# A change to a kernel

A Trainium2 kernel in raw Bass. Each change is traced through the code before it is run; then its result is given, and at the end why.

## The kernel

This version passes the check below. Parts that the changes do not touch are left out, as marked.

~~~python
from contextlib import ExitStack
import numpy as np
import concourse.bass as bass
from concourse import mybir
F32 = mybir.dt.float32
F32R = mybir.dt.float32r
I32 = mybir.dt.int32
ACT = mybir.ActivationFunctionType
ALU = mybir.AluOpType
AX_X = mybir.AxisListType.X
B, S, D = 16, 128, 128
E, F = 8, 512
NE = E + 1
FC = F // 128
SLOTS = NE * FC
TB = 4
NT = B // TB
N = TB * S
H, DH = 16, 8
SCALE = float(np.float32(1.0) / np.sqrt(DH).astype(np.float32))
LANGS, RANK = 4, 16
NEG = -1.0e30
GI, GJ = 4, 4
# ... lines 24 to 27 left out
HALVES = 2
# ... lines 29 to 33 left out
for _f in range(NT):
    if _f < 2:
        FIRST_AUX.append((("bias", "setup")[_f], 0, 0))
    if _f:
# ... lines 38 to 43 stand in the diff
LATER_SLOT = {3: 0, 5: 1, 9: 2, 11: 3, 13: 4}
ACT_SLOT = {7: 1, 10: 2}
SPLIT_SLOT = 8
def build(nc, a, out):
    with ExitStack() as ctx:
        def sb(name, shape, dt=F32):
            return ctx.enter_context(nc.sbuf_tensor(name, shape, dt))
        def sem(name):
            return ctx.enter_context(nc.semaphore(name))
        def dram(name, shape):
            return nc.dram_tensor(name, shape, F32, kind="Internal").ap()
        q_rows = dram("q_rows", (ROW_MASK, GI, B * S))
        k_rows = dram("k_rows", (ROW_MASK + 1, GI, B * S))
        mask_row = dram("mask_row", (B, S))
# ... lines 58 to 65 stand in the diff
        one_minus = sb("one_minus", [128, B])
        gates = sb("gates", [128, NE, B])
# ... lines 68 to 76 stand in the diff
        lora_b_nat = sb("lora_b_nat", [128, LANGS, RANK])
        lora_a_t = sb("lora_a_t", [128, 64])
        lora_b_t = sb("lora_b_t", [64, D])
        embed = sb("embed", [LANGS, D])
        lang_i = sb("lang_i", [64, B], I32)
        lang_f = sb("lang_f", [64, B])
        lang_of = sb("lang_of", [64, 2])
        lang_sel = sb("lang_sel", [64, B])
        lang_one = sb("lang_one", [LANGS, B])
        len_i = sb("len_i", [B, 1], I32)
        len_f = sb("len_f", [B, 1])
# ... lines 88 to 93 stand in the diff
        x1_lo = sb("x1_lo", [128, NT, N], F32R)
        act_p = [sb(f"act_p{n}", [128, N]) for n in range(3)]
        act_hi = [sb(f"act_hi{n}", [128, N], F32R) for n in range(3)]
        act_lo = [sb(f"act_lo{n}", [128, N], F32R) for n in range(3)]
        xg = sb("xg", [128, TB, S])
        xg_hi = [sb(f"xg_hi{n}", [128, N], F32R) for n in range(3)]
        xg_lo = [sb(f"xg_lo{n}", [128, N], F32R) for n in range(3)]
        x_in = sb("x_in", [128, TB, D])
        side_in = sb("side_in", [128, TB, D])
        lap_zy = sb("lap_zy", [128, TB, S])
        dif_a = sb("dif_a", [128, TB, D])
# ... lines 105 to 112 left out
        b_diag = stage[:, 0:2 * D].rearrange("p (k d) -> p k d", k=2)
        b_cols = stage[:, 2 * D:4 * D].rearrange("p (k d) -> p k d", k=2)
        b_sum = stage[:, 4 * D:5 * D]
        x3_t = side_in
        x3_stage = lap_zy
        low_sel = dif_a[0:64]
        one_sel = dif_b[0:LANGS]
        v_stage = stage[:, 0:TB * H * VW].rearrange("p (b h w) -> p b h w", b=TB, h=H)
        phase1 = ExitStack()
        def sb1(name, shape, dt=F32):
            return phase1.enter_context(nc.sbuf_tensor(name, shape, dt))
# ... lines 124 to 127 left out
        def sb2(name, shape, dt=F32):
            return phase2.enter_context(nc.sbuf_tensor(name, shape, dt))
# ... lines 130 to 134 left out
        for tiles, constant in ((k_blocks, 0.0), (q_plain, 1.0), (q_blocks, 0.0), (k_plain, 1.0)):
            for tile in tiles:
                end += int(np.prod(tile.shape[1:]))
# ... lines 138 to 140 left out
        neg_max = [sb2(f"neg_max{n}", [128, 2, H]) for n in range(2)]
        max_rows = [sb2(f"max_rows{n}", [2 * H, S]) for n in range(2)]
        self_arg = [sb2(f"self_arg{n}", [128, H]) for n in range(2)]
        self_exp = [sb2(f"self_exp{n}", [128, H]) for n in range(4)]
        probs_t = [sb2(f"probs_t{n}", [128, GJ, S]) for n in range(4)]
        v_prev = [sb2(f"v_prev{n}", [128, PAIR, H, VW]) for n in range(2)]
        v_self = [sb2(f"v_self{n}", [128, PAIR, H, DH]) for n in range(2)]
        x3_nat = [sb2(f"x3_nat{n}", [128, PAIR, D]) for n in range(2)]
        v_blocks = [sb2(f"v_blocks{n}", [128, GI * V_STEP]) for n in range(2)]
        pv_own = [sb2(f"pv_own{n}", [128, HALVES, S]) for n in range(2)]
        v_self_w = [sb2(f"v_self_w{n}", [128, H, DH]) for n in range(2)]
        denom = [sb2(f"denom{n}", [128, H]) for n in range(2)]
        rdenom = [sb2(f"rdenom{n}", [128, H]) for n in range(2)]
        numer = [sb2(f"numer{n}", [128, H, DH]) for n in range(2)]
        attn = [sb2(f"attn{n}", [128, H, DH]) for n in range(2)]
# ... lines 156 to 163 left out
        aux_ps = phase1p.enter_context(bank("aux_ps"))
        phase1p.close()
        s_ps = [ctx.enter_context(bank(f"s_ps{n}")) for n in range(2)]
        st_ps = [ctx.enter_context(bank(f"st_ps{n}")) for n in range(2)]
# ... lines 168 to 174 stand in the diff
        w_loaded = [sem(f"w_loaded{n}") for n in range(3)]
        w_hi_done, w_lo_done = sem("w_hi_done"), sem("w_lo_done")
        gate_loaded, gates_ready = sem("gate_loaded"), sem("gates_ready")
        self_summed = sem("self_summed")
# ... lines 179 to 182 left out
        dve_step = sem("dve_step")
        lap_ready = sem("lap_ready")
        dif_ready = sem("dif_ready")
        aux_written, aux_rounded, aux_drained = sem("aux_written"), sem("aux_rounded"), sem("aux_drained")
# ... lines 187 to 190 left out
        xg_made, xg_rounded, xg_ready = sem("xg_made"), sem("xg_rounded"), sem("xg_ready")
# ... lines 192 to 215 left out
        attn_done = sem("attn_done")
        attn_turned, attn_copied = sem("attn_turned"), sem("attn_copied")
        out_written, out_ready = sem("out_written"), sem("out_ready")
        out_stored = [sem(f"out_stored{n}") for n in range(2)]
# ... lines 220 to 227 stand in the diff
            e, k = divmod(w, 3)
            src = (a["L1_cond_" + "W" + "gud"[k]][e] if e < E else a["L1_cond_" + "S" + "gud"[k]])
            return src.rearrange("(c p) d -> p c d", p=128) if k == 2 else src
        def part_raw(w):
            t = w_raw[w % 3][:]
            return t.rearrange("p (c d) -> p c d", c=FC) if w % 3 == 2 else t
# ... lines 234 to 251 left out
        def wait(eng, semaphore, value):
            if not isinstance(value, int) or value > 0:
                eng.wait_ge(semaphore, value)
        block = ctx.enter_context(nc.Block())
        @block.sync
        def _(sp):
            def load_part(w):
                if w >= 3:
                    sp.wait_ge(w_lo_done, w - 2)
                sp.dma_start(part_raw(w), part_src(w)).then_inc(w_loaded[w % 3], 16)
# ... lines 262 to 265 left out
            def load_side(f):
                if f:
                    sp.wait_ge(aux_written, aux_of("side", f - 1) + 1)
                sp.dma_start(side_in[:], blockwise(a["fside_BxSxS_0"][TB * f:TB * f + TB])).then_inc(side_loaded, 16)
            def store_rows(dst, tok, places):
                of_place = dst[0:ROW_MASK].rearrange("(j s r) i n -> j s (r i) n", j=GJ, s=3)
# ... lines 272 to 275 left out
            def later_stores(t, n):
                sp.wait_ge(aux_drained, n + 3)
                store_rows(k_rows, bass.ds(t * N, N), K_SLOTS)
                sp.wait_ge(aux_drained, n + 4)
                sp.dma_start(blockwise(v_prev_d[bass.ds(t * TB, TB)]),
                             v_stage.rearrange("p b h w -> p b (h w)")).then_inc(later_stored, 16)
# ... lines 282 to 293 stand in the diff
                    kind, f, b = step
                    n = aux_of(*step)
                    if kind == "diffuse" and f + 1 < NT:
                        load_x(f + 1)
                    if kind == "query":
                        sp.wait_ge(aux_drained, n + 1)
# ... lines 300 to 302 left out
                    if kind == "natural":
                        sp.wait_ge(aux_drained, n + 1)
# ... lines 305 to 309 left out
            sp.dma_start(k_rows[ROW_MASK:], mask_row.rearrange("b s -> (b s)").unsqueeze(0).unsqueeze(0)
                         .to_broadcast([1, GI, B * S])).then_inc(later_stored, 16)
            with sp.Fori(1, NT) as t:
                later_stores(t - 1, (t - 1) * len(LATER_AUX) + N_FIRST)
            def load_blocks(dst, src, tok, semaphore):
                for j in range(GJ):
                    r = slice(3 * DH * j, 3 * DH * (j + 1))
                    sp.dma_start(dst[r, :, j].bitcast(F32), src[r, :, tok]).then_inc(semaphore, 16)
            def load_first(p, m):
                tok = bass.ds(p * PAIR * S, PAIR * S)
                load_blocks(k_blocks[m % 2], k_rows, tok, first_loaded[m % 2])
                sp.dma_start(k_blocks[m % 2][ROW_MASK:ROW_MASK + 1].rearrange("p i j n -> p (i j) n").bitcast(F32),
                             mask_row.rearrange("b s -> (b s)").unsqueeze(0).unsqueeze(0)[:, :, tok]
                             .to_broadcast([1, H, PAIR * S])).then_inc(first_loaded[m % 2], 16)
# ... lines 324 to 356 left out
            for m in range(2):
                sp.dma_start(q_blocks[m][ROW_MASK:ROW_MASK + 1].rearrange("p i j n -> p (i j) n").bitcast(F32),
                             k_plain[m][127:128, 0:1].bitcast(F32).to_broadcast([1, H, PAIR * S])).then_inc(ones_placed, 16)
# ... lines 360 to 378 left out
        def _(pe):
            mm, turn = nc.tensor.matmul, nc.tensor.transpose
            def three(dst, w_h, w_l, x_h, x_l, start=True, stop=True):
                mm(dst, w_h, x_h, start=start, stop=False)
                mm(dst, w_h, x_l, start=False, stop=False)
                return mm(dst, w_l, x_h, start=False, stop=stop)
            def diffuse(f):
                pe.wait_ge(dif_ready, f + 1)
# ... lines 387 to 393 stand in the diff
                n = aux_of(kind, f, b)
                pe.wait_ge(aux_drained, n)
                if kind == "diffuse":
                    diffuse(f)
                elif kind == "bias":
                    pe.wait_ge(cols_spread, 1)
# ... lines 400 to 412 stand in the diff
                        pe.wait_ge(proj_ready, 2)
                    three(aux_ps[:], w_qkv_h[:, 0], w_qkv_l[:, 0], in_hi[:], in_lo[:]).then_inc(aux_written, 1)
                else:
                    tok = slice(b * S, (b + 1) * S)
                    three(aux_ps[:, 0:3 * D], in_hi[:, tok], in_lo[:, tok], w_qkv_h[:].rearrange("p k d -> p (k d)"),
                          w_qkv_l[:].rearrange("p k d -> p (k d)")).then_inc(aux_written, 1)
            def later_step(m, t):
                pe.wait_ge(aux_drained, t * len(LATER_AUX) + N_FIRST + m)
                kind = LATER_AUX[m]
                if kind == "lora_a":
                    pe.wait_ge(acc_drained, t + 1)
                    last = mm(aux_ps[0:64, :], lora_a_t[:], x1[:, t].rearrange("p b s -> p (b s)"), start=True, stop=True)
                elif kind == "lora_b":
                    mm(aux_ps[:], lora_b_t[:], low_sel.rearrange("p b s -> p (b s)"), start=True, stop=False)
                    last = mm(aux_ps[:], embed[:], one_sel.rearrange("p b s -> p (b s)"), start=False, stop=True)
                elif kind == "key":
                    pe.wait_ge(in_lo_ready, t + 1)
                    last = three(aux_ps[:], w_qkv_h[:, 1], w_qkv_l[:, 1], in_hi[:], in_lo[:])
                elif kind == "value":
                    for b in range(TB):
                        tok = slice(b * S, (b + 1) * S)
# ... lines 434 to 440 stand in the diff
                chunk = slice(c * 128, (c + 1) * 128)
                if isinstance(t, int) and c == 0:
                    pe.wait_ge(w_lo_done, 3 * e + 1)
                wait(pe, silu_done, t * SLOTS + k - 2)
                three(g_ps[k % 3][:], w_hi[:, e, 0, chunk], w_lo[:, e, 0, chunk], x1_hi[:, t], x1_lo[:, t])\
                    .then_inc(g_written, 1)
            def up_product(t, k):
                e, c = divmod(k, FC)
                chunk = slice(c * 128, (c + 1) * 128)
                if c == 0:
                    if isinstance(t, int):
                        pe.wait_ge(w_lo_done, 3 * e + 2)
                    pe.wait_ge(xg_ready, t * NE + e + 1)
                wait(pe, prod_done, t * SLOTS + k - 2)
                three(u_ps[k % 3][:], w_hi[:, e, 1, chunk], w_lo[:, e, 1, chunk], xg_hi[e % 3][:], xg_lo[e % 3][:])\
                    .then_inc(u_written, 1)
            def down_product(t, k):
                e, c = divmod(k, FC)
# ... lines 459 to 461 left out
                if k == 0:
                    wait(pe, acc_drained, t)
                pe.wait_ge(act_lo_done, t * SLOTS + k + 1)
# ... lines 465 to 475 stand in the diff
                for step in first_at(k):
                    first_step(*step)
                if k >= 2:
                    down_product(0, k - 2)
            with pe.Fori(1, NT) as t:
                for k in range(SLOTS):
                    gate_product(t, k)
# ... lines 483 to 489 left out
            def half(n):
                return slice(n % 2 * S, (n % 2 + 1) * S)
            def scores(b, n, i):
                if i == 0:
                    pe.wait_ge(first_loaded[n // 2 % 2], loaded(b, n, 6))
                wait(pe, max_done, b * GI + i - 1)
                mm(s_ps[i % 2][:], q_plain[n // 2 % 2][0:ROW_MASK + 1, i, half(n)],
                   k_blocks[n // 2 % 2][0:ROW_MASK + 1, i, :, half(n)], start=True, stop=True).then_inc(s_written, 1)
# ... lines 498 to 504 stand in the diff
                    pe.wait_ge(second_loaded[n // 2 % 2], loaded(b, n, 5))
                    pe.wait_ge(max_placed[n % 2], placed(b, n))
                wait(pe, exp_done, b * GI + i - 1)
                mm(st_ps[i % 2][:], k_plain[n // 2 % 2][0:ROW_MAX + 2, i, half(n)],
                   q_blocks[n // 2 % 2][0:ROW_MAX + 2, i, :, half(n)], start=True, stop=True).then_inc(st_written, 1)
            def weigh(b, n, i):
# ... lines 511 to 516 left out
                mm(pv_ps[i // 2][:], v_blocks[n % 2][:, window:window + 128], probs_t[i][:].rearrange("p j s -> p (j s)"),
                   start=(i % 2 == 0), stop=(i % 2 == 1)).then_inc(pv_written, 1)
            def turn_pv(b, n):
                for taken in pv_taken:
# ... lines 521 to 531 stand in the diff
            def body(b, n, first=False, s_next=True, turn_next=True):
                if turn_next:
                    turn_max(b + 1, n + 1)
                for i in range(GI):
# ... lines 536 to 560 left out
            pe.wait_ge(aux_drained, LAST_STEP)
# ... lines 562 to 566 left out
            pe.wait_ge(aux_drained, LAST_STEP + 1)
            pe.wait_ge(ones_placed, 32)
            body(0, 0, first=True)
            pe.wait_ge(aux_drained, LAST_STEP + 3)
            body(1, 1)
            pe.wait_ge(aux_drained, LAST_STEP + 4)
# ... lines 573 to 577 left out
            weigh(B - 1, B - 1, GI - 1)
            turn_pv(B - 1, B - 1)
            turn_attn(B - 1, B - 1)
            project(B - 1, B - 1)
# ... lines 582 to 595 stand in the diff
            def first_step(kind, f, b):
                n = aux_of(kind, f, b)
                if kind in ("natural", "setup", "bias"):
                    return
                act.wait_ge(aux_written, n + 1)
                if kind == "diffuse":
                    activation(x1_hi[:, f], aux_ps[:], ACT.Identity)
                    activation(x1[:, f].rearrange("p b s -> p (b s)"), aux_ps[:], ACT.Identity).then_inc(aux_rounded, 1)
                elif kind == "side":
                    activation(in_hi[:], aux_ps[:], ACT.Identity).then_inc(aux_rounded, 1)
                else:
                    wait(act, rows_stored, 48 * f)
                    activation(rows_hi[:], aux_ps[:], ACT.Identity, bias=cols[:, 0:1]).then_inc(aux_rounded, 1)
            def later_step(m, t):
                n = t * len(LATER_AUX) + N_FIRST + m
                if LATER_AUX[m] == "lora_b":
                    act.wait_ge(aux_drained, n + 1)
                    activation(in_hi[:], x3_t[:].rearrange("p b s -> p (b s)"), ACT.Identity).then_inc(in_rounded, 1)
                elif LATER_AUX[m] == "key":
                    act.wait_ge(aux_written, n + 1)
                    act.wait_ge(rows_stored, t * 48 + 48 * NT)
                    activation(rows_hi[:], aux_ps[:], ACT.Identity, bias=cols[:, 1:2]).then_inc(aux_rounded, 1)
            def silu(t, k):
                wait(act, act_lo_done, t * SLOTS + k - 2)
                act.wait_ge(g_written, t * SLOTS + k + 1)
                activation(act_p[k % 3][:], g_ps[k % 3][:], ACT.Silu).then_inc(silu_done, 1)
# ... lines 622 to 625 left out
            def round_xg(t, e):
                wait(act, u_written, t * SLOTS + (e - 3) * FC + FC)
                act.wait_ge(xg_made, t * NE + e + 1)
                activation(xg_hi[e % 3][:], xg[:].rearrange("p b s -> p (b s)"), ACT.Identity).then_inc(xg_rounded, 1)
            split_part(0)
            split_part(1)
# ... lines 632 to 651 stand in the diff
                activation(w_qkv_h[:, 1:3], w_raw4[:, 1:3], ACT.Identity).then_inc(proj_hi, 1)
            for k in range(SLOTS):
                e, c = divmod(k, FC)
                for step in first_at(k - 1):
# ... lines 656 to 659 left out
                if e + 1 < NE and c < 3:
                    split_part(3 * (e + 1) + c)
# ... lines 662 to 665 left out
            with act.Fori(1, NT) as t:
                for k in range(SLOTS):
                    e, c = divmod(k, FC)
# ... lines 669 to 677 left out
            def copy_max(b, n):
# ... lines 679 to 681 left out
                activation(max_rows[n % 2][:], max_ps[0:2 * H, 0:S], ACT.Identity).then_inc(max_copied, 1)
# ... lines 683 to 689 left out
            def take_first(b, n):
                act.wait_ge(pv_written, b * GI + 2)
                wait(act, pv_turned, b - 1)
                for j in range(GJ):
                    rows = slice(32 * j, 32 * j + 32)
                    last = activation(pv_own[n % 2][rows, 0], pv_ps[0][rows, j * S:(j + 1) * S], ACT.Identity)
                last.then_inc(pv_taken[0], 1)
            def copy_attn(b, n):
                act.wait_ge(attn_turned, b + 1)
                activation(attn_t[n % 2][:], out_ps[:, 2 * D:3 * D], ACT.Identity).then_inc(attn_copied, 1)
# ... lines 700 to 723 left out
        def _(dve):
            tt, stt, ts = nc.vector.tensor_tensor, nc.vector.scalar_tensor_tensor, nc.vector.tensor_scalar
            steps = [0]
            def chain(ins):
                steps[0] += 1
                ins.then_inc(dve_step, 1)
                dve.wait_ge(dve_step, steps[0])
            def over_s(z):
                return z.unsqueeze(2).to_broadcast([z.shape[0], TB, S])
            def diffuse_ops(f):
                x = x_in
                z = z_all[:, :, TB * f:TB * f + TB]
                def ready():
                    dve.wait_ge(x_loaded, 16 * (f + 1))
# ... lines 738 to 749 stand in the diff
                ]
            def first_step(kind, f, b):
                n = aux_of(kind, f, b)
                if kind == "natural":
                    m = TB * f + b
                    dve.wait_ge(aux_written, n + 1)
# ... lines 756 to 762 stand in the diff
                    tt(b_sum, aux_ps[:, 0:D], bias_nat[:, 0], ALU.add).then_inc(bias_done, 1)
                    tt(bias_kp[:], aux_ps[:, 2 * D:3 * D], bias_nat[:, 1], ALU.add).then_inc(bias_done, 1)
                    dve.wait_ge(bias_done, 2)
# ... lines 766 to 773 stand in the diff
                if kind == "setup":
                    dve.wait_ge(aux_written, n + 1)
                    nc.vector.tensor_copy(lora_a_t[:], aux_ps[:, 0:64])
                    nc.vector.tensor_copy(lora_b_t[:], aux_ps[0:64, 128:256]).then_inc(aux_drained, 1)
                    return
                dve.wait_ge(aux_rounded, rounded_of(kind, f))
                if kind == "diffuse":
                    tt(x1_lo[:, f], aux_ps[:], x1_hi[:, f].bitcast(F32), ALU.subtract).then_inc(aux_drained, 1)
                elif kind == "side":
                    tt(in_lo[:], aux_ps[:], in_hi[:].bitcast(F32), ALU.subtract).then_inc(aux_drained, 1)
                else:
                    stt(rows_lo[:], aux_ps[:], cols[:, 0:1], rows_hi[:].bitcast(F32), ALU.add, ALU.subtract)\
                        .then_inc(aux_drained, 1)
            def sum_self(f, b):
                m = TB * f + b
                dve.wait_ge(prod_made, m + 1)
                nc.vector.tensor_reduce(self_score[:, m].rearrange("p (i j) -> p i j", i=GI),
                                        qk_prod[b % 2][:].rearrange("p (j r i) -> p i j r", i=GI, j=GJ),
                                        AX_X, ALU.add).then_inc(self_summed, 1)
            def later_step(m, t):
                n = t * len(LATER_AUX) + N_FIRST + m
                kind = LATER_AUX[m]
                flat = x3_t[:].rearrange("p b s -> p (b s)")
                if kind != "key":
                    dve.wait_ge(aux_written, n + 1)
                if kind == "lora_a":
                    nc.vector.tensor_copy(one_sel, over_s(lang_one[:, bass.ds(t * TB, TB)]))
                    tt(low_sel, aux_ps[0:64].rearrange("p (b s) -> p b s", b=TB),
                       over_s(lang_sel[:, bass.ds(t * TB, TB)]), ALU.mult).then_inc(aux_drained, 1)
                elif kind == "lora_b":
                    tt(flat, x1[:, t].rearrange("p b s -> p (b s)"), aux_ps[:], ALU.add).then_inc(aux_drained, 1)
                elif kind == "key":
                    dve.wait_ge(aux_rounded, t + N_ROUNDED + 1)
                    stt(rows_lo[:], aux_ps[:], cols[:, 1:2], rows_hi[:].bitcast(F32), ALU.add, ALU.subtract)\
                        .then_inc(aux_drained, 1)
                elif kind == "value":
                    dve.wait_ge(ones_set, 1)
                    dve.wait_ge(later_stored, t * 32 + 16)
                    tt(v_stage[:, :, :, 0:DH], aux_ps[:].rearrange("p (b h r) -> p b h r", b=TB, r=DH),
                       bias_nat[:, 2].rearrange("p (h r) -> p h r", r=DH).unsqueeze(1).to_broadcast([128, TB, H, DH]),
# ... lines 814 to 820 stand in the diff
            def product(t, k):
                dve.wait_ge(u_written, t * SLOTS + k + 1)
                dve.wait_ge(silu_done, t * SLOTS + k + 1)
                tt(act_p[k % 3][:], act_p[k % 3][:], u_ps[k % 3][:], ALU.mult).then_inc(prod_done, 1)
            def split_act(t, k):
                dve.wait_ge(act_hi_done, t * SLOTS + k + 1)
                tt(act_lo[k % 3][:], act_p[k % 3][:], act_hi[k % 3][:].bitcast(F32), ALU.subtract).then_inc(act_lo_done, 1)
            def add_experts(t):
# ... lines 829 to 835 stand in the diff
            chain(ts(one_minus[:], shared_b[:], -1.0, 1.0, ALU.mult, ALU.add))
            tt(gates[:, 0:E], probs_b[:].rearrange("p (b e) -> p e b", e=E),
# ... lines 838 to 843 stand in the diff
                chain(nc.vector.tensor_copy(lang_f[:], lang_i[:]))
                ts(lang_sel[:], lang_f[:], lang_of[:, 0:1], None, ALU.is_equal)
                ts(lang_one[:], lang_f[0:LANGS], lang_of[0:LANGS, 1:2], None, ALU.is_equal)
                ts(mask_sb[:], key_pos[:], len_f[:, 0:1], NEG, ALU.is_ge, ALU.mult).then_inc(mask_ready, 1)
                dve.wait_ge(proj_hi, 2)
                nc.vector.tensor_copy(b_cols, cols[:, 2:4].unsqueeze(2).to_broadcast([128, 2, D])).then_inc(cols_spread, 1)
                stt(w_qkv_l[:, 0], w_raw4[:, 0], SCALE, w_qkv_h[:, 0].bitcast(F32), ALU.mult, ALU.subtract).then_inc(proj_ready, 1)
                tt(w_qkv_l[:, 1:3], w_raw4[:, 1:3], w_qkv_h[:, 1:3].bitcast(F32), ALU.subtract).then_inc(proj_ready, 1)
            pre = {}
            for f in range(1, NT):
                for n, op in enumerate(diffuse_ops(f)):
# ... lines 855 to 886 left out
            def split_max(b, n):
                own = self_score[:, b].rearrange("p (i j) -> p i j", i=GI)
                part = neg_max[n % 2][:].rearrange("p c (i j) -> p c i j", i=GI)
                dve.wait_ge(max_done, b * GI + GI)
                tt(max_all[n % 2][:], max_key[n % 2][:], own, ALU.max).then_inc(small_step, 1)
                wait(dve, max_turned, b - 1)
                dve.wait_ge(small_step, b * 2 + 1)
                ts(part[:, 0].bitcast(F32R), max_all[n % 2][:], -1.0, None, ALU.mult).then_inc(small_step, 1)
                wait(dve, self_exp_done, b - 1)
                tt(self_arg[n % 2][:].rearrange("p (I j c) -> p I c j", I=HALVES, j=GJ),
                   self_score[:, b].rearrange("p (I c j) -> p I c j", I=HALVES, j=GJ),
                   max_all[n % 2][:].rearrange("p (I c) j -> p I c j", I=HALVES), ALU.subtract).then_inc(self_arg_ready, 1)
                dve.wait_ge(small_step, b * 2 + 2)
                stt(part[:, 1], max_all[n % 2][:], -1.0, part[:, 0], ALU.mult, ALU.subtract).then_inc(max_split, 1)
            def take_second(b, n):
                dve.wait_ge(pv_written, b * GI + GI)
                for j in range(GJ):
                    rows = slice(32 * j, 32 * j + 32)
                    last = nc.vector.tensor_copy(pv_own[n % 2][rows, 1], pv_ps[1][rows, j * S:(j + 1) * S])
                last.then_inc(pv_taken[1], 1)
            def normalise(b, n):
                pv = out_ps[:, 0:H * VROW].rearrange("p (h w) -> p h w", w=VROW)
                dve.wait_ge(pv_turned, b + 1)
                dve.wait_ge(self_exp_done, b + 1)
                tt(denom[n % 2][:], pv[:, :, DH], self_exp[n % 4][:], ALU.add).then_inc(norm_step, 1)
                dve.wait_ge(self_weighted, b + 1)
                tt(numer[n % 2][:], pv[:, :, 0:DH], v_self_w[n % 2][:], ALU.add).then_inc(norm_step, 1)
# ... lines 914 to 916 left out
                tt(attn[n % 2][:], numer[n % 2][:], rdenom[n % 2][:].unsqueeze(2).to_broadcast([128, H, DH]),
                   ALU.mult).then_inc(attn_done, 1)
            def make_out(b, n):
                dve.wait_ge(out_written, b + 1)
                x = x3_nat[n // 2 % 2][:, n % 2]
                tt(x, out_ps[:, 3 * D:4 * D], x, ALU.add).then_inc(out_ready, 1)
# ... lines 923 to 960 left out
        def _(pool):
            tt = nc.gpsimd.tensor_tensor
            def over_s(z):
                return z.unsqueeze(2).to_broadcast([z.shape[0], TB, S])
# ... lines 965 to 971 stand in the diff
                tt(w_lo[:, w // 3, w % 3], w_raw[w % 3][:], w_hi[:, w // 3, w % 3].bitcast(F32), ALU.subtract)\
                    .then_inc(w_lo_done, 1)
            def gate_x(t, e):
                wait(pool, xg_ready, t * NE + e)
                tt(xg[:], x1[:, t], over_s(gates[:, e, bass.ds(t * TB, TB)]), ALU.mult).then_inc(xg_made, 1)
            def split_xg(t, e):
                pool.wait_ge(xg_rounded, t * NE + e + 1)
                tt(xg_lo[e % 3][:], xg[:].rearrange("p b s -> p (b s)"), xg_hi[e % 3][:].bitcast(F32), ALU.subtract)\
                    .then_inc(xg_ready, 1)
            def multiply_self(f, b):
                m = TB * f + b
# ... lines 983 to 997 stand in the diff
                    gate_x(0, e + 1)
                if e + 1 < NE and c < 3:
                    split_part(3 * (e + 1) + c)
                if e + 1 < NE and c == 2:
                    split_xg(0, e + 1)
# ... lines 1003 to 1008 left out
            with pool.Fori(1, NT - 1) as t:
                for e in range(NE):
                    gate_x(t, e)
                    split_xg(t, e)
            for e in range(NE):
                gate_x(NT - 1, e)
                split_xg(NT - 1, e)
                for tile, constant, experts in FILLS:
                    if e == min(experts + 2, NE - 1):
                        pool.wait_ge(down_done, SLOTS * (NT - 1) + experts * FC)
                        nc.gpsimd.memset(tile[:].bitcast(F32), constant).then_inc(blocks_filled, 1)
            def place_max(b, n):
                for c in range(2):
                    pool.dma_start(q_blocks[n // 2 % 2][ROW_MAX + c:ROW_MAX + c + 1, :, :, n % 2 * S:(n % 2 + 1) * S]
                                   .rearrange("p i j s -> p (i j) s").bitcast(F32),
                                   max_rows[n % 2][c * H:(c + 1) * H]).then_inc(max_placed[n % 2], 16)
            def place_values(b, n):
                for half in range(HALVES):
                    to = v_blocks[n % 2][:, 2 * half * V_STEP:2 * (half + 1) * V_STEP].rearrange("p (c x) -> p c x", c=HALVES)
                    nc.gpsimd.tensor_copy(to[:, :, 0:128].rearrange("p c (j y) -> p j c y", j=GJ)[:, :, :, 0:VW],
                                          v_prev[n // 2 % 2][:, n % 2, half * H // 2:(half + 1) * H // 2]
                                          .rearrange("p (j c) w -> p j c w", j=GJ)).then_inc(v_placed, 1)
            def weigh_self(b, n, place_next):
# ... lines 1032 to 1037 left out
                tt(v_self_w[n % 2][:], v_self[n // 2 % 2][:, n % 2], self_exp[n % 4][:].unsqueeze(2).to_broadcast([128, H, DH]),
                   ALU.mult).then_inc(self_weighted, 1)
# ... lines 1040 to 1050 left out
            body(0, 0)
            body(1, 1)
            with pool.Fori(0, B // TB - 1) as g:
                for n in range(2, TB + 2):
# ... lines 1055 to 1065 stand in the diff
        lap[s, s] = -2.0
        lap[abs(s - 1), s] += 1.0
        lap[S - 1 - abs(S - 2 - s), s] += 1.0
    lang_of = np.zeros((LANGS * RANK, 2), np.float32)
# ... lines 1070 to 1077 stand in the diff
def laid_out(name, value):
    rows = value.shape[:-1]
    if name in ("L3_cond_Wq", "L3_cond_Wk", "L3_cond_bq", "L3_cond_bk"):
        return np.moveaxis(value.reshape(*rows, GI, GJ, DH), -3, -1).reshape(value.shape)
    if name in ("L3_cond_Wv", "L3_cond_bv"):
        return value.reshape(*rows, HALVES, GI // HALVES, GJ, DH).swapaxes(-3, -2).reshape(value.shape)
    if name == "L3_cond_Wo":
        return value.reshape(HALVES, GI // HALVES, GJ, DH, D).swapaxes(1, 2).reshape(value.shape)
    return value
def kernel(**inputs):
    import concourse.bacc as bacc
# ... lines 1089 to 1096 stand in the diff
    build(nc, args, out)
    result = run_bass_kernel_spmd(nc, [arrays], core_ids=[0])
    return result.results[0]["out"]
~~~

## The check

Each version is built for the chip and then run in the instruction-level simulator with its race detector on. The run must end, and the outputs must be finite and agree with the reference within bounds. A version can fail by a data race, a semaphore race, a deadlock, NaN or inf, wrong values, a read of memory that it has not written, or a refusal by the build. The simulator fills memory that was never written with NaN and refuses most reads of bytes that still belong to an earlier tile. The race detector takes semaphore waits and drains, with what follows from them, as order. Queue order serves between TensorE's matmuls and transposes, except in the row-tile case below; on another engine it does not order a compute instruction's write after an earlier compute instruction's read, whatever the distance. It also counts as data races, when nothing orders them, two engines on one PSUM bank and 32-partition quadrant, reads included; two matmuls from different row tiles of one tiling mode into one bank and quadrant; and two Pool instructions in which different Q7 cores both read or both write the same 16 partitions, the cores being counted from each operand's start partition. A wait on an engine's compute instruction covers its earlier compute instructions. Most reads of SBUF or PSUM bytes last written under another tensor's name are refused, padding included.

## Change 1, to the kernel above

~~~diff
--- before.py
+++ after.py
@@ -38,6 +38,7 @@
         FIRST_AUX.append(("diffuse", _f, 0))
     FIRST_AUX += [("side", _f, 0), ("query", _f, 0)] + [("natural", _f, b) for b in range(TB)]
 FIRST_AUX_SLOT = 4
+AHEAD = 3
 LAST_AUX = {(0, 1): 2, (0, 3): 3, (1, 1): 4}
 N_FIRST = 1 + len(FIRST_AUX)
 LATER_AUX = ["lora_a", "lora_b", "key", "value", "x_natural"]
@@ -58,8 +59,8 @@
         v_prev_d = dram("v_prev_d", (B, S, H * VW))
         v_self_d = dram("v_self_d", (B, S, D))
         x3_d = dram("x3_d", (B, S, D))
-        ident = sb("ident", [128, 128])
-        lap_t = sb("lap_t", [128, 128])
+        squares = sb("squares", [128, 2, 128])
+        ident, lap_t = squares[:, 0], squares[:, 1]
         z_all = sb("z_all", [128, 3, B])
         probs_b = sb("probs_b", [128, B * E])
         shared_b = sb("shared_b", [128, B])
@@ -68,9 +69,8 @@
         w_raw4 = sb("w_raw4", [128, 4, D])
         w_qkv_h = sb("w_qkv_h", [128, 3, D], F32R)
         w_qkv_l = sb("w_qkv_l", [128, 3, D], F32R)
-        bias_nat = sb("bias_nat", [128, 3, D])
+        bias_nat = sb("bias_nat", [128, 4, D])
         bias_kp = sb("bias_kp", [128, D])
-        bo_b = sb("bo_b", [128, D])
         cols = sb("cols", [128, 4])
         z_own = sb("z_own", [128, B])
         lora_a_nat = sb("lora_a_nat", [64, D])
@@ -88,6 +88,7 @@
         key_pos = sb("key_pos", [B, S])
         mask_sb = sb("mask_sb", [B, S])
         self_score = sb("self_score", [128, B, H])
+        warm = sb("warm", [128, 2])
         w_raw = [sb(f"w_raw{n}", [128, F]) for n in range(3)]
         x1 = sb("x1", [128, NT, TB, S])
         x1_hi = sb("x1_hi", [128, NT, N], F32R)
@@ -168,7 +169,8 @@
         pv_ps = [ctx.enter_context(bank(f"pv_ps{n}")) for n in range(2)]
         out_ps = ctx.enter_context(bank("out_ps"))
         max_ps = ctx.enter_context(bank("max_ps"))
-        diff_loaded = sem("diff_loaded")
+        squares_loaded, z_loaded = sem("squares_loaded"), sem("z_loaded")
+        warm_set = sem("warm_set")
         small_loaded = sem("small_loaded")
         x_loaded = sem("x_loaded")
         side_loaded = sem("side_loaded")
@@ -220,8 +222,7 @@
         small_step, norm_step = sem("small_step"), sem("norm_step")
         self_arg_ready = sem("self_arg_ready")
         bias_done = sem("bias_done")
-        N_DIFF = 5
-        N_SMALL = 17
+        N_SMALL = 10
         def vec(ap, p):
             return ap.unsqueeze(0).to_broadcast([p, ap.shape[0]])
         def part_src(w):
@@ -282,12 +283,27 @@
                 sp.wait_ge(aux_drained, n + 5)
                 sp.dma_start(blockwise(x3_d[bass.ds(t * TB, TB)]), x3_stage[:]).then_inc(later_stored, 16)
             load_x(0)
+            sp.dma_start(squares[:], a["squares"].rearrange("k p s -> p k s")).then_inc(squares_loaded, 16)
             for w in range(3):
                 load_part(w)
+            def small(dst, src):
+                sp.dma_start(dst, src).then_inc(small_loaded, 16)
+            small(w_raw4[:], a["w_proj"].rearrange("k p d -> p k d"))
+            small(bias_nat[:].rearrange("p k d -> p (k d)"), vec(a["b_proj"], 128))
+            small(cols[:, 2:4], a["b_in"])
+            small(lora_a_nat[:], a["L2_cond_lora_A"].rearrange("l r d -> (l r) d"))
+            small(lora_b_nat[:], a["L2_cond_lora_B"].rearrange("l d r -> d l r"))
+            small(embed[:], a["L2_cond_lang_embed"])
+            small(lang_i[:], vec(a["itok_B_0_3"], 64))
+            small(lang_of[:], a["lang_of"])
+            small(len_i[:], a["itok_B_18_1004"].unsqueeze(1))
+            small(key_pos[:], a["key_pos"])
             load_side(0)
+            for w in range(3, 3 + AHEAD):
+                load_part(w)
             load_x(1)
             for k in range(SLOTS):
-                e, c = divmod(k, FC)
+                e, c = divmod(k + AHEAD, FC)
                 if e + 1 < NE and c < 3:
                     load_part(3 * (e + 1) + c)
                 for step in first_at(k - 1):
@@ -387,7 +403,7 @@
                 pe.wait_ge(lap_ready, f + 1)
                 for b in range(TB):
                     dst = aux_ps[:, b * S:(b + 1) * S]
-                    mm(dst, dif_a[:, b], ident[:], start=True, stop=False)
+                    mm(dst, dif_a[:, b], ident, start=True, stop=False)
                     last = mm(dst, x_in[:, b], lap_zy[:, b], start=False, stop=True)
                 last.then_inc(aux_written, 1)
             def first_step(kind, f, b):
@@ -400,13 +416,13 @@
                     mm(aux_ps[:, 0:2 * D], b_cols[:, 0], w_raw4[:, 0:2].rearrange("p k d -> p (k d)"), start=True, stop=True)
                     mm(aux_ps[:, 2 * D:3 * D], b_cols[:, 1], w_raw4[:, 1], start=True, stop=True).then_inc(aux_written, 1)
                 elif kind == "setup":
-                    turn(aux_ps[:, 0:64], lora_a_nat[:], ident[0:64, 0:64])
-                    turn(aux_ps[0:64, 128:256], lora_b_nat[:].rearrange("p l r -> p (l r)"), ident[:])\
+                    turn(aux_ps[:, 0:64], lora_a_nat[:], squares[0:64, 0, 0:64])
+                    turn(aux_ps[0:64, 128:256], lora_b_nat[:].rearrange("p l r -> p (l r)"), ident)\
                         .then_inc(aux_written, 1)
                 elif kind == "side":
                     pe.wait_ge(side_loaded, 16 * (f + 1))
                     for c in range(TB):
-                        last = turn(aux_ps[:, c * S:(c + 1) * S], side_in[:, c], ident[:])
+                        last = turn(aux_ps[:, c * S:(c + 1) * S], side_in[:, c], ident)
                     last.then_inc(aux_written, 1)
                 elif kind == "query":
                     if f == 0:
@@ -434,7 +450,7 @@
                         last = three(aux_ps[:, tok], in_hi[:, tok], in_lo[:, tok], w_qkv_h[:, 2], w_qkv_l[:, 2])
                 else:
                     for b in range(TB):
-                        last = turn(aux_ps[:, b * S:(b + 1) * S], x3_t[:, b], ident[:])
+                        last = turn(aux_ps[:, b * S:(b + 1) * S], x3_t[:, b], ident)
                 last.then_inc(aux_written, 1)
             def gate_product(t, k):
                 e, c = divmod(k, FC)
@@ -465,11 +481,14 @@
                 last = three(acc_ps[:], w_hi[:, e, 2, chunk], w_lo[:, e, 2, chunk], act_hi[k % 3][:], act_lo[k % 3][:],
                              start=(k == 0), stop=(k == SLOTS - 1))
                 last.then_inc(down_done, 1)
-            pe.wait_ge(diff_loaded, 16 * N_DIFF)
+            pe.wait_ge(squares_loaded, 16)
             diffuse(0)
             pe.wait_ge(aux_drained, 1)
+            for k in range(3):
+                gate_product(0, k)
             for k in range(SLOTS):
-                gate_product(0, k)
+                if k >= 3:
+                    gate_product(0, k)
                 up_product(0, k)
                 if k == FIRST_AUX_SLOT - 1:
                     pe.wait_ge(small_loaded, 16 * N_SMALL)
@@ -498,7 +517,7 @@
             def turn_max(b, n):
                 pe.wait_ge(max_split, b + 1)
                 wait(pe, max_copied, b)
-                turn(max_ps[0:2 * H, 0:S], neg_max[n % 2][:].rearrange("p c h -> p (c h)"), ident[:])\
+                turn(max_ps[0:2 * H, 0:S], neg_max[n % 2][:].rearrange("p c h -> p (c h)"), ident)\
                     .then_inc(max_turned, 1)
             def scores_t(b, n, i):
                 if i == 0:
@@ -521,11 +540,11 @@
                     pe.wait_ge(taken, b + 1)
                 wait(pe, out_ready, b)
                 for half in range(HALVES):
-                    last = turn(out_ps[:, half * D:(half + 1) * D], pv_own[n % 2][:, half], ident[:])
+                    last = turn(out_ps[:, half * D:(half + 1) * D], pv_own[n % 2][:, half], ident)
                 last.then_inc(pv_turned, 1)
             def turn_attn(b, n):
                 pe.wait_ge(attn_done, b + 1)
-                turn(out_ps[:, 2 * D:3 * D], attn[n % 2][:].rearrange("p h r -> p (h r)"), ident[:]).then_inc(attn_turned, 1)
+                turn(out_ps[:, 2 * D:3 * D], attn[n % 2][:].rearrange("p h r -> p (h r)"), ident).then_inc(attn_turned, 1)
             def project(b, n):
                 pe.wait_ge(attn_copied, b + 1)
                 mm(out_ps[:, 3 * D:4 * D], attn_t[n % 2][:], w_raw4[:, 3], start=True, stop=True).then_inc(out_written, 1)
@@ -582,14 +601,13 @@
         @block.scalar
         def _(act):
             activation = nc.scalar.activation
-            def small(dst, src, semaphore=small_loaded):
+            def small(dst, src, semaphore):
                 act.dma_start(dst, src).then_inc(semaphore, 16)
-            for n, z in enumerate(("condB_zX", "condB_zY", "condB_zR")):
-                small(z_all[:, n], vec(a[z], 128), diff_loaded)
-            small(lap_t[:], a["lap_t"], diff_loaded)
-            small(ident[:], a["ident"], diff_loaded)
+            small(z_all[:].rearrange("p k b -> p (k b)"), vec(a["z"], 128), z_loaded)
             small(probs_b[:], a["fside_Bx8_0"].rearrange("b e -> (b e)").unsqueeze(0).to_broadcast([128, B * E]), gate_loaded)
             small(shared_b[:], vec(a["condB_sharedgateprob"], 128), gate_loaded)
+            act.wait_ge(warm_set, 1)
+            activation(warm[:, 1:2], warm[:, 0:1], ACT.Silu)
             def split_part(w):
                 act.wait_ge(w_loaded[w % 3], 16 * (w // 3 + 1))
                 activation(w_hi[:, w // 3, w % 3], w_raw[w % 3][:], ACT.Identity).then_inc(w_hi_done, 1)
@@ -632,20 +650,6 @@
             first_step("diffuse", 0, 0)
             round_xg(0, 0)
             split_part(2)
-            for n, w in enumerate("qkvo"):
-                small(w_raw4[:, n], a["L3_cond_W" + w])
-            for n, v in enumerate(("bq", "bk", "bv")):
-                small(bias_nat[:, n], vec(a["L3_cond_" + v], 128))
-            small(bo_b[:], vec(a["L3_cond_bo"], 128))
-            small(cols[:, 2:3], a["L3_cond_b_self"].rearrange("a b d -> d (a b)"))
-            small(cols[:, 3:4], a["L3_cond_b_prev"].rearrange("a b d -> d (a b)"))
-            small(lora_a_nat[:], a["L2_cond_lora_A"].rearrange("l r d -> (l r) d"))
-            small(lora_b_nat[:], a["L2_cond_lora_B"].rearrange("l d r -> d l r"))
-            small(embed[:], a["L2_cond_lang_embed"])
-            small(lang_i[:], vec(a["itok_B_0_3"], 64))
-            small(lang_of[:], a["lang_of"])
-            small(len_i[:], a["itok_B_18_1004"].unsqueeze(1))
-            small(key_pos[:], a["key_pos"])
             def round_projections():
                 act.wait_ge(small_loaded, 16 * N_SMALL)
                 activation(w_qkv_h[:, 0], w_raw4[:, 0], ACT.Identity, scale=SCALE).then_inc(proj_hi, 1)
@@ -738,12 +742,16 @@
                     if f:
                         dve.wait_ge(aux_written, aux_of("diffuse", f - 1) + 1)
                     chain(tt(dif_a[:, :, 1:D - 1], x[:, :, 0:D - 2], x[:, :, 2:D], ALU.add))
+                def scale():
+                    if f == 0:
+                        dve.wait_ge(z_loaded, 16)
+                    chain(tt(dif_a[:], dif_a[:], over_s(z[:, 0]), ALU.mult))
                 return [
                     ready,
                     lambda: chain(ts(dif_a[:, :, 0:D:D - 1], x[:, :, 1:D - 1:D - 3], 2.0, None, ALU.mult)),
                     lambda: chain(stt(dif_a[:], x[:], -2.0, dif_a[:], ALU.mult, ALU.add)),
-                    lambda: chain(tt(dif_a[:], dif_a[:], over_s(z[:, 0]), ALU.mult)),
                     lambda: chain(stt(dif_b[:], x[:], 1.0, x[:], ALU.subtract, ALU.mult)),
+                    scale,
                     lambda: chain(tt(dif_b[:], dif_b[:], over_s(z[:, 2]), ALU.mult)),
                     lambda: chain(tt(dif_a[:], dif_a[:], dif_b[:], ALU.subtract)),
                     lambda: tt(dif_a[:], dif_a[:], x[:], ALU.add).then_inc(dif_ready, 1),
@@ -756,7 +764,7 @@
                     wait(dve, self_stored[b % 2], 16 * (m // 2))
                     wait(dve, prod_made, m - 1)
                     tt(stage[:, b % 2 * 3 * D:(b % 2 + 1) * 3 * D], aux_ps[:, 0:3 * D],
-                       bias_nat[:].rearrange("p k d -> p (k d)"), ALU.add).then_inc(aux_drained, 1)
+                       bias_nat[:, 0:3].rearrange("p k d -> p (k d)"), ALU.add).then_inc(aux_drained, 1)
                     return
                 if kind == "bias":
                     dve.wait_ge(aux_written, n + 1)
@@ -766,8 +774,8 @@
                     ts(bias_nat[:, 0], b_sum, SCALE, None, ALU.mult).then_inc(bias_done, 1)
                     tt(bias_nat[:, 1], aux_ps[:, D:2 * D], bias_nat[:, 1], ALU.add).then_inc(bias_done, 1)
                     dve.wait_ge(bias_done, 4)
-                    tt(b_diag[:, 0], bias_nat[:, 0], ident[:], ALU.mult).then_inc(bias_done, 1)
-                    tt(b_diag[:, 1], bias_kp[:], ident[:], ALU.mult).then_inc(bias_done, 1)
+                    tt(b_diag[:, 0], bias_nat[:, 0], ident, ALU.mult).then_inc(bias_done, 1)
+                    tt(b_diag[:, 1], bias_kp[:], ident, ALU.mult).then_inc(bias_done, 1)
                     dve.wait_ge(bias_done, 6)
                     nc.vector.tensor_reduce(cols[:, 0:2], b_diag, AX_X, ALU.add).then_inc(aux_drained, 1)
                     return
@@ -814,7 +822,7 @@
                        ALU.add).then_inc(aux_drained, 1)
                 else:
                     tt(x3_stage[:], aux_ps[:].rearrange("p (b s) -> p b s", b=TB),
-                       bo_b[:].unsqueeze(1).to_broadcast([128, TB, D]), ALU.add).then_inc(aux_drained, 1)
+                       bias_nat[:, 3].unsqueeze(1).to_broadcast([128, TB, D]), ALU.add).then_inc(aux_drained, 1)
             def split_input(t):
                 dve.wait_ge(in_rounded, t + 1)
                 tt(in_lo[:], x3_t[:].rearrange("p b s -> p (b s)"), in_hi[:].bitcast(F32), ALU.subtract).then_inc(in_lo_ready, 1)
@@ -829,7 +837,7 @@
                 dve.wait_ge(down_done, t * SLOTS + SLOTS)
                 x = x1[:, t].rearrange("p b s -> p (b s)")
                 tt(x, x, acc_ps[:], ALU.add).then_inc(acc_drained, 1)
-            dve.wait_ge(diff_loaded, 16 * N_DIFF)
+            nc.vector.memset(warm[:], 0.0).then_inc(warm_set, 1)
             for op in diffuse_ops(0):
                 op()
             dve.wait_ge(gate_loaded, 32)
@@ -838,6 +846,10 @@
                one_minus[:].unsqueeze(1).to_broadcast([128, E, B]), ALU.mult).then_inc(gates_ready, 1)
             nc.vector.tensor_copy(gates[:, E], shared_b[:]).then_inc(gates_ready, 1)
             first_step("diffuse", 0, 0)
+            flat = xg[:].rearrange("p b s -> p (b s)")
+            tt(xg[:], x1[:, 0], over_s(gates[:, 0, 0:TB]), ALU.mult).then_inc(xg_made, 1)
+            dve.wait_ge(xg_rounded, 1)
+            tt(xg_lo[0][:], flat, xg_hi[0][:].bitcast(F32), ALU.subtract).then_inc(xg_ready, 1)
             def small_work():
                 dve.wait_ge(small_loaded, 16 * N_SMALL)
                 nc.vector.tensor_copy(len_f[:], len_i[:])
@@ -965,7 +977,7 @@
             def scale_lap(f):
                 if f:
                     pool.wait_ge(aux_written, aux_of("diffuse", f - 1) + 1)
-                tt(lap_zy[:], lap_t[:].unsqueeze(1).to_broadcast([128, TB, S]),
+                tt(lap_zy[:], lap_t.unsqueeze(1).to_broadcast([128, TB, S]),
                    over_s(z_all[:, 1, TB * f:TB * f + TB]), ALU.mult).then_inc(lap_ready, 1)
             def split_part(w):
                 pool.wait_ge(w_hi_done, w + 1)
@@ -983,15 +995,14 @@
                 pool.wait_ge(aux_drained, aux_of("natural", f, b) + 1)
                 wait(pool, self_summed, m - 1)
                 tt(qk_prod[b % 2][:], nat[b % 2][:, 0], nat[b % 2][:, 1], ALU.mult).then_inc(prod_made, 1)
-            pool.wait_ge(diff_loaded, 16 * N_DIFF)
+            pool.wait_ge(squares_loaded, 16)
+            pool.wait_ge(z_loaded, 16)
             scale_lap(0)
             split_part(0)
             split_part(1)
             pool.wait_ge(gates_ready, 2)
+            split_part(2)
             pool.wait_ge(aux_drained, 1)
-            gate_x(0, 0)
-            split_xg(0, 0)
-            split_part(2)
             for k in range(SLOTS):
                 e, c = divmod(k, FC)
                 if e + 1 < NE and c == 1:
@@ -1055,11 +1066,20 @@
                     body(g * TB + n, n)
             for b in range(B - 2, B):
                 body(b, b % TB, turn_next=b + 1 < B)
-INPUTS = ["x", "condB_zX", "condB_zY", "condB_zR", "fside_Bx8_0", "condB_sharedgateprob", "itok_B_0_3",
-          "fside_BxSxS_0", "itok_B_18_1004", "L1_cond_Wg", "L1_cond_Wu", "L1_cond_Wd", "L1_cond_Sg", "L1_cond_Su",
-          "L1_cond_Sd", "L2_cond_lora_A", "L2_cond_lora_B", "L2_cond_lang_embed", "L3_cond_Wq", "L3_cond_bq",
-          "L3_cond_Wk", "L3_cond_bk", "L3_cond_Wv", "L3_cond_bv", "L3_cond_Wo", "L3_cond_bo", "L3_cond_b_prev",
-          "L3_cond_b_self"]
+def flat_inputs(inputs):
+    stacked = {
+        "z": ("condB_zX", "condB_zY", "condB_zR"),
+        "w_proj": ("L3_cond_Wq", "L3_cond_Wk", "L3_cond_Wv", "L3_cond_Wo"),
+        "b_proj": ("L3_cond_bq", "L3_cond_bk", "L3_cond_bv", "L3_cond_bo"),
+        "b_in": ("L3_cond_b_self", "L3_cond_b_prev"),
+    }
+    arrays = {name: laid_out(name, np.asarray(value)) for name, value in inputs.items()}
+    for name, parts in stacked.items():
+        arrays[name] = np.stack([arrays.pop(part) for part in parts])
+    for name in ("z", "b_proj"):
+        arrays[name] = arrays[name].reshape(-1)
+    arrays["b_in"] = arrays["b_in"].reshape(2, D).T
+    return arrays
 def shape_constants():
     lap = np.zeros((S, S), np.float32)
     for s in range(S):
@@ -1070,8 +1090,7 @@
     lang_of[:, 0] = np.arange(LANGS * RANK) // RANK
     lang_of[:, 1] = np.arange(LANGS * RANK)
     return {
-        "ident": np.eye(128, dtype=np.float32),
-        "lap_t": lap,
+        "squares": np.stack([np.eye(128, dtype=np.float32), lap]),
         "lang_of": lang_of,
         "key_pos": np.tile(np.arange(S, dtype=np.float32), (B, 1)),
     }
@@ -1089,8 +1108,8 @@
     from concourse.bass_utils import run_bass_kernel_spmd
     nc = bacc.Bacc("TRN2", target_bir_lowering=False, num_devices=1)
     arrays, args = {}, {}
-    for name, value in [(n, inputs[n]) for n in INPUTS] + list(shape_constants().items()):
-        value = np.ascontiguousarray(laid_out(name, np.asarray(value)))
+    for name, value in {**flat_inputs(inputs), **shape_constants()}.items():
+        value = np.ascontiguousarray(value)
         arrays[f"in_{name}"] = value
         args[name] = nc.dram_tensor(f"in_{name}", value.shape, mybir.dt.from_np(value.dtype), kind="ExternalInput").ap()
     out = nc.dram_tensor("out", (B, S, D), F32, kind="ExternalOutput").ap()
~~~

### Trace

1. Hunks in order.
 - AHEAD = 3 is added.
 - `ident` and `lap_t` become views of `squares` [128,2,128].
 - `bias_nat` grows to 4 rows and `bo_b` goes; `warm` [128,2] is new.
 - `diff_loaded` splits into `squares_loaded` and `z_loaded`; `warm_set` is new; `N_SMALL` drops from 17 to 10.
 - SP now loads `squares`, ten small tensors and parts 3 to 5 before its loop, and its loop uses k + AHEAD.
 - PE issues gate products 0 to 2 ahead of the loop.
 - ACT loads `z_all` in one DMA and runs a warming Silu; its small loads go.
 - DVE moves the z multiply (`scale`), sets `warm`, and makes `xg` and `xg_lo[0]` for expert 0.
 - Pool drops gate_x(0,0) and split_xg(0,0), and moves split_part(2) ahead of the `aux_drained` wait.
 - The host stacks the inputs.

2. Host shapes. `z` is three (16,) vectors, stacked and flattened to 48, and the destination is [128,48]. `b_proj` is 4 x 128 = 512, matching `bias_nat` flattened. `w_proj` is [4,128,128], rearranged to [128,4,128]. `b_in` is reshape(2,D).T = [128,2], matching `cols[:, 2:4]`. The layout permutation runs per tensor before stacking. The natural step now reads `bias_nat[:, 0:3]`, 384 columns, against `aux_ps[:, 0:3 * D]`. Shapes agree. Whether `inputs` holds names outside the old INPUTS list is not printed.

3. Load counts. The `small(...)` calls on SP are w_raw4, bias_nat, cols, lora_a_nat, lora_b_nat, embed, lang_i, lang_of, len_i and key_pos: 10. Waits at 16 * 10 need every one complete. `squares_loaded` and `z_loaded` carry one DMA each and are waited at 16.

4. Who waits for `squares`? PE and Pool do directly. DVE reads `ident` in the bias step after `dve.wait_ge(aux_written, n + 1)`, and PE raised that after its own `squares_loaded` wait. DVE reads z in `scale` after `z_loaded` 16, and Pool waits for both. `bias_nat[:, 3]` is read long after DVE's `small_loaded` wait. The removed `diff_loaded` waits are all replaced.

5. SP prefetch. Parts 3, 4, 5 wait for `w_lo_done` 1, 2, 3. At k=0, divmod(3,4) = (0,3) loads nothing; k=1 gives (1,0), part 6, waiting for `w_lo_done` 4; k=2 gives part 7; k=29 gives (8,0), and 8+1<9 is false. The last part is 26 at k=27 (7,2). Every part is loaded once. Could it deadlock? Part w at slot k needs part w-3 split by Pool at slot k-1. Early on, `w_lo_done` 3 needs ACT's split_part(2), which follows round_xg(0,0), which needs DVE's `xg_made`. DVE needs x, z and the gate loads, all issued already. The k=1 wait needs Pool's split_part(3) at slot 0, whose DMA SP issued before its loop. A middle trip, k=13, has divmod(16,4) = (4,0), part 15, waiting for `w_lo_done` 13, which is part 12, split at slot 12. Printed first steps take their SP transfers from earlier slots, so no cycle appears; the exact `first_at` body is left out.

6. PE gate products. k=0 waits for `w_lo_done` 1. The values k-2 = -2, -1, 0 make `wait` skip, and three distinct g_ps banks are written. k=3 waits for `silu_done` 1 before reusing g_ps[0]. `aux_drained` 1 covers x1_lo and x1_hi. Slot 35 waits for `silu_done` 33 as before. That holds.

7. Warming Silu. The memset raises `warm_set` 1, ACT waits for it, then reads column 0 and writes column 1. The read bytes are initialised.

8. Reordered diffusion. `ready`, the ts, both stt, `scale` and the following multiply and subtract are chained until the last tt. `dif_b` is written from x before `dif_a` is scaled, and neither result depends on the other. The list still has eight entries, so enumeration indices hold. For f > 0, the first op still waits for the earlier `aux_written`.

9. Shared counters `xg_made` and `xg_ready` now have two incrementers. DVE makes `xg_made` 1, ACT rounds, DVE waits for `xg_rounded` 1 and raises `xg_ready` 1. Pool's gate_x(0,1) waits for `xg_ready` 1 before writing xg and raising `xg_made` 2. Pool cannot supply the first value of either counter. Its overwrite of xg follows both ACT's and DVE's reads. The total per block stays 9.

10. split_part(2) waits for `w_hi_done` 3, which follows round_xg(0,0) on ACT; that now depends on DVE's `xg_made`, and on Pool only through scale_lap(0), which stands ahead of split_part(2), so no cycle. `aux_drained` 1 and `gates_ready` 2 both precede gate_x(0,1).

11. Operands of the new DVE instruction `tt(xg[:], x1[:, 0], over_s(gates[:, 0, 0:TB]), ALU.mult)`. x1[:, 0] is written by ACT with `aux_rounded`, and first_step waits for that. `xg_lo[0]` reads xg after `xg_rounded`, which follows `xg_made`. What of `gates[:, 0]`? Its writer is the DVE instruction `tt(gates[:, 0:E], ...).then_inc(gates_ready, 1)`, not wrapped in `chain`. Only Pool waits for `gates_ready` in the printed lines.

12. Is there an indirect order? Between the gates write and the new read, DVE issues the copy to `gates[:, E]`, waits for `aux_rounded`, and issues the x1_lo subtraction. `aux_rounded` 1 comes from ACT, after `aux_written` 1 from PE. PE waited for `squares_loaded`, `dif_ready` 1 and `lap_ready` 1. `dif_ready` was raised before the gates write, and Pool's scale_lap(0) runs before its `gates_ready` wait. Nothing in that chain follows the gates write. The last `chain` wait covers `one_minus`, one instruction earlier.

13. Does queue order serve? The Trainium skill's VectorE page says the DRAIN between operations does not make a same-engine read after write safe and that the vendor's compiler wants a semaphore. It also reports that one intervening DVE operation removed the measured staleness. Two stand here, so the numbers should be right. The detector, however, takes waits and drains as order, and neither links this pair. Its stated queue-order rule names TensorE, and for other engines names only write after read, so some doubt remains over this direction.

14. Space: `squares` replaces two equal tensors, the `bias_nat` row replaces `bo_b`, and `warm` adds 8 bytes before padding. Growth is negligible.

15. Weighing. Shapes, counts, prefetch and counters close. The one open access is DVE reading `gates[:, 0, 0:TB]`, which DVE wrote with only a `gates_ready` increment that it never waits for. Pool's former gate_x(0,0) sat behind `pool.wait_ge(gates_ready, 2)`; the move left that wait behind. The forecast is a data race on `gates`, with a pass possible should distance on the Vector queue count for a read after a write.

Verdict before the run: it fails with a data race (chance of passing: 40 in 100).

### Result

The version failed with a data race.

~~~text
RaceCondition: Single-core race (core 0)
READ(gates) without proper synchronization with prior op WRITE(gates) which is DVE instruction #11, but this READ is only synchronized with DVE instructions through #10.
Prior Instruction I-3197 : DVE TensorTensor wait:S[dve_step]>=8 out=[dt.float32@gates_set:[[144, 128], [1, 128]]] in=[dt.float32@probs_b_set:[[128, 128], [1, 8], [8, 16]], dt.float32@one_minus_set:[[16, 128], [0, 8], [1, 16]]] op=AluOpType.mult  update:S[gates_ready]++1
Current Instruction I-3201 : DVE TensorTensor out=[dt.float32@xg_set:[[512, 128], [1, 512]]] in=[dt.float32@x1_set:[[2048, 128], [1, 512]], dt.float32@gates_set:[[144, 128], [1, 4], [0, 128]]] op=AluOpType.mult  update:S[xg_made]++1
~~~

## Trying a fix

Step 11 found it. I-3197 is the `gates[:, 0:E]` write, DVE #11; I-3201 is the new `xg` product, synchronized only through #10, `one_minus` (`dve_step` 8). DVE needs its own wait: `gates_ready` 2, both increments, directly before the read.

~~~diff
--- before.py
+++ after.py
@@ -847,4 +847,5 @@
             nc.vector.tensor_copy(gates[:, E], shared_b[:]).then_inc(gates_ready, 1)
             first_step("diffuse", 0, 0)
+            dve.wait_ge(gates_ready, 2)
             flat = xg[:].rearrange("p b s -> p (b s)")
             tt(xg[:], x1[:, 0], over_s(gates[:, 0, 0:TB]), ALU.mult).then_inc(xg_made, 1)
~~~

Both increments of `gates_ready` are issued on DVE before the new wait, with nothing after the wait needed to complete them, so it cannot deadlock; 2 is the printed total, so no increment is left uncounted. The `gates` read is then ordered after its write. `xg` and `xg_lo[0]` are already covered by `xg_rounded` and `xg_ready`. The remaining risk is a later fault that this early race hid, perhaps in left-out lines; a pass is much likelier. Chance of passing: 88 in 100.

The patched version passed the check.

The run confirms that the missing wait was the only fault the check met; the patched version was not run on a chip. The patch is a cure: it makes the `gates` write finish before the new DVE read. It gives up no part of the change. The same line could stand right after the copy to `gates[:, E]`, ahead of `first_step("diffuse", 0, 0)`, where it would order more than this read needs.

## Why change 1 failed

The rule is the check's: waits and drains make order, and queue order on DVE does not cover this read after a write. Before the change the expert-0 gating of the first block was Pool's `gate_x(0, 0)`, behind `pool.wait_ge(gates_ready, 2)`; that wait stayed with Pool.

For the chip the case is open. The Trainium skill's VectorE page says that the automatic DRAIN does not make such a read safe, yet reports that one intervening DVE operation removed the measured staleness. Two stand here, so stale gates are unlikely, but this pair was not run on a chip.

The trace in hindsight. The verdict was right, though it left a chance of 40 in 100 for a pass. Steps 11 and 12 decided it: the missing wait, and the detour through `aux_rounded` that leads back, on DVE, only as far as `dif_ready`. The result settles step 13's doubt: two intervening DVE instructions do not order a read after a write for the checker. Step 2 left unprinted input names open and step 5 the `first_at` body; the patched version keeps those parts and passes, so neither fails the check.

To carry over. When work moves from one engine to another, list the waits that stood before it on the old engine and look for each on the new one, even where the new engine itself wrote the operand: for the checker, that read on DVE still needs a drain, or a wait that covers the writer, on its own semaphore or on that of a later DVE instruction, or an order that follows from such waits through other engines.
